# A change to a kernel

A Trainium2 kernel in raw Bass. Each change is traced through the code before it is run; then its result is given, and at the end why.

## The inputs

The reference program's inputs, by name, type and shape:

~~~text
x: float32 [6250, 64]
src: int32 [206250]
dst: int32 [206250]
edge_attr_16: float32 [206250, 16]
edge_attr_32: float32 [206250, 32]
L0_gnn_W1: float32 [80, 64]
L0_gnn_b1: float32 [64]
L0_gnn_Wres: float32 [64, 64]
L0_gnn_bres: float32 [64]
L1_gnn_Wq0: float32 [64, 64]
L1_gnn_bq0: float32 [64]
L1_gnn_Wk0: float32 [64, 64]
L1_gnn_bk0: float32 [64]
L1_gnn_Wv0: float32 [64, 64]
L1_gnn_bv0: float32 [64]
L1_gnn_We0: float32 [32, 64]
L1_gnn_Ws0: float32 [64, 64]
L1_gnn_bs0: float32 [64]
L1_gnn_Wq1: float32 [64, 64]
L1_gnn_bq1: float32 [64]
L1_gnn_Wk1: float32 [64, 64]
L1_gnn_bk1: float32 [64]
L1_gnn_Wv1: float32 [64, 64]
L1_gnn_bv1: float32 [64]
L1_gnn_We1: float32 [32, 64]
L1_gnn_Ws1: float32 [64, 64]
L1_gnn_bs1: float32 [64]
L1_gnn_Wq2: float32 [64, 64]
L1_gnn_bq2: float32 [64]
L1_gnn_Wk2: float32 [64, 64]
L1_gnn_bk2: float32 [64]
L1_gnn_Wv2: float32 [64, 64]
L1_gnn_bv2: float32 [64]
L1_gnn_We2: float32 [32, 64]
L1_gnn_Ws2: float32 [64, 64]
L1_gnn_bs2: float32 [64]
L1_gnn_prelu_a: float32 []
~~~

## The kernel

This version passes the check below. Parts that the changes do not touch are left out, as marked.

~~~python
import numpy as np
from contextlib import ExitStack
import concourse.bass as bass
from concourse import mybir
F32 = mybir.dt.float32
I32 = mybir.dt.int32
I16 = mybir.dt.int16
BF16 = mybir.dt.bfloat16
ALU = mybir.AluOpType
ACT = mybir.ActivationFunctionType
AX = mybir.AxisListType
BIG = 2.0 ** 99
EPS = 1e-5
T = 8
BE = 128 * T
BIAS = 6
W = 42
SL = 4
# ... lines 19 to 27 left out
        self.peel = (self.blocks - 3) % 3
        self.smax = W + self.blocks + -(-(n + 1) // W) + 3 + 3
        assert self.idle + W <= self.nc and self.smax <= 512
class At:
    def __init__(self, i, c):
        self.i, self.c = i, c
    def __add__(self, d):
        return At(self.i, self.c + d)
    def __sub__(self, d):
        return At(self.i, self.c - d)
    @property
    def slot(self):
        return self.c % 3
    def times(self, k, add):
        return self.i * k + (self.c // 3 * k + add)
    def value(self):
        return self.i * 3 + self.c
# ... lines 45 to 48 left out
def build(nc, z, a, ctx):
    B, NCOL, NT, SM = z.blocks, z.nc, z.tiles, z.smax
    N = z.n
    def sb(name, shape, dt=F32):
        return ctx.enter_context(nc.sbuf_tensor(name, shape, dt))
    def pb(name, shape, dt=F32):
        return ctx.enter_context(nc.psum_tensor(name, shape, dt))
    def sem(name):
        return ctx.enter_context(nc.semaphore(name))
    XR = sb("XR", [128, NT, 64])
    WK = sb("WK", [128, NT, 64])
    hT = sb("hT", [65, NCOL])
# ... lines 61 to 72 stand in the diff
    cmat = sb("cmat", [128, W])
    cmb = sb("cmb", [128, W], BF16)
    idb = sb("idb", [128, 128], BF16)
    e0 = sb("e0", [64, 1])
    f0 = sb("f0", [128, 1])
# ... lines 78 to 95 left out
    stg = sb("stg", [128, SL, 4, 192])
    stq = sb("stq", [128, SL, 4, 192], BF16)
    rq = sb("rq", [128, SL, 4, 64])
    Gall = sb("Gall", [128, 3 * T * 128])
    G = [Gall[:, 128 * T * u:128 * T * u + 128 * T].rearrange("p (j c) -> p j c", c=128) for u in range(3)]
# ... lines 101 to 131 left out
    pE = [pb(f"pE{u}", [128, T * 64]) for u in range(3)]
    pY = pb("pY", [128, 512])
    pQ = pb("pQ", [128, 512])
    pS = pb("pS", [128, 512])
    pG = pb("pG", [128, 512])
# ... lines 137 to 142 left out
        return nc.dram_tensor(name, shape, dt, kind="Internal").ap()
    PT = dram("PT", [NCOL, 192], BF16)
    D16 = dram("D16", [B, BE], I16)
    KV = [dram(f"KV{l}", [NCOL, 128]) for l in range(3)]
    QT = [dram(f"QT{l}", [NCOL, 192], BF16) for l in range(3)]
    def place(names):
        return {n: k + 1 for k, n in enumerate(names)}
    def row(v, m):
        return v.rearrange("(a m) -> a m", a=1) if m else v
    s_w = sem("weights_landed")
    s_x = sem("x_landed")
    s_fl = sem("firsts_landed")
    s_dw = sem("dst_landed")
    s_dn = sem("narrow_dst_stored")
    s_o = sem("out_landed")
    su_V, su_P, su_G = sem("setup_V"), sem("setup_P"), sem("setup_G")
# ... lines 159 to 165 left out
                + [f"flg{u}" for u in range(3)] + [f"one{u}" for u in range(3)])
    pSP = place(["t0", "d0", "t1", "d1", "f0", "s0", "s1", "g0", "g1"])
    pSG = place(["ident0", "cmat0", "e00", "ones", "ident", "cmat", "e0", "row", "iota", "hone", "acc"])
    idle = float(z.idle)
    def sync_setup(e):
# ... lines 171 to 190 stand in the diff
    def scalar_setup(e):
        e.dma_start(fl[:, 0, :], a["dst_first"]).then_inc(s_fl, 16)
        e.dma_start(fl[:, 1, :], a["dst_last"]).then_inc(s_fl, 16)
    def pool_setup(e):
        e.memset(ident[:, :], 0.0).then_inc(su_G, 1)
# ... lines 196 to 199 left out
        e.affine_select(out=ident[:, :], in_=ident[:, :], compare_op=ALU.not_equal, fill=1.0,
                        base=0, pattern=[[-1, 128]], channel_multiplier=1).then_inc(su_G, 1)
        e.affine_select(out=cmat[:, :], in_=cmat[:, :], compare_op=ALU.not_equal, fill=1.0,
                        base=-127, pattern=[[128, W]], channel_multiplier=1).then_inc(su_G, 1)
# ... lines 204 to 208 left out
        e.memset(hT[64:65, :], 1.0).then_inc(su_G, 1)
        e.wait_ge(su_G, pSG["hone"])
        e.memset(acc[:, :], 0.0).then_inc(su_G, 1)
    def vector_setup(e):
# ... lines 213 to 216 left out
        e.tensor_copy(idb[:, :], ident[:, :]).then_inc(su_V, 1)
# ... lines 218 to 220 left out
        e.tensor_tensor(wi[:, 0, :], fl[:, 1, :], fl[:, 0, :], ALU.subtract).then_inc(su_V, 1)
# ... lines 222 to 224 left out
        e.tensor_scalar(wi[:, 1, :], wf[:, 0, :], 1.0 / W, None, ALU.mult).then_inc(su_V, 1)
# ... lines 226 to 228 left out
        e.scalar_tensor_tensor(wf[:, 0, :], wf[:, 1, :], -float(W), wf[:, 0, :], ALU.mult, ALU.add).then_inc(su_V, 1)
        e.wait_ge(su_V, pSV["rest"])
        e.tensor_scalar(wf[:, 2, :], wf[:, 0, :], 0.0, None, ALU.is_lt).then_inc(su_V, 1)
        e.tensor_scalar(wf[:, 3, :], wf[:, 0, :], float(W), None, ALU.is_ge).then_inc(su_V, 1)
# ... lines 233 to 237 left out
        e.tensor_tensor(pe_[:, 0, 0:B], wf[:, 1, :], wf[:, 3, :], ALU.add).then_inc(su_V, 1)
        e.wait_ge(su_V, pSV["windows"])
        e.tensor_tensor(pe_[:, 0, 0:B], pe_[:, 0, 0:B], wf[:, 2, :], ALU.subtract).then_inc(su_V, 1)
        e.wait_ge(su_V, pSV["fix"])
        e.tensor_scalar(pe_[:, 0, 0:B], pe_[:, 0, 0:B], 1.0, None, ALU.add).then_inc(su_V, 1)
        e.wait_ge(su_V, pSV["windows1"])
        e.tensor_tensor_scan(pe_[:, 1, 1:B + 1], pe_[:, 3, 0:B], pe_[:, 0, 0:B], 0.0,
                             ALU.mult, ALU.add).then_inc(su_V, 1)
        e.wait_ge(su_V, pSV["scan"])
        e.scalar_tensor_tensor(pe_[:, 2, 0:B], pe_[:, 1, 0:B], -float(W), flf[:, 0, :],
                               ALU.mult, ALU.add).then_inc(su_V, 1)
        e.wait_ge(su_V, pSV["delta"])
        e.tensor_tensor(pe_[:, 0, 0:B - 1], pe_[:, 2, 1:B], pe_[:, 2, 0:B - 1], ALU.subtract).then_inc(su_V, 1)
# ... lines 251 to 253 left out
        e.tensor_copy(pcol[0:HB, :, :], pQ[0:HB, 0:4].rearrange("p (a b) -> p a b", a=2)).then_inc(su_V, 1)
        e.tensor_copy(f0[:, :], pQ[:, 4:5]).then_inc(su_V, 1)
        e.wait_ge(su_V, pSV["pcol"])
        for k in range(2):
            e.tensor_scalar(cmp_[0:HB, k, :], iof[0:HB, :], pcol[0:HB, 0, k:k + 1], None,
                            ALU.is_ge).then_inc(su_V, 1)
            e.tensor_scalar(dlh[0:HB, k, :], ones[0:HB, :], pcol[0:HB, 1, k:k + 1], None,
                            ALU.mult).then_inc(su_V, 1)
        e.wait_ge(su_P, pSP["g1"])
        e.wait_ge(su_V, pSV["f0"])
        e.scalar_tensor_tensor(bf[:, :], iof[:, :], float(W), pG[:, 0:SM], ALU.mult, ALU.add).then_inc(su_V, 1)
        e.wait_ge(su_V, pSV["base"])
        e.tensor_scalar(bf[:, :], bf[:, :], f0[:, 0:1], idle, ALU.add, ALU.min).then_inc(su_V, 1)
        e.tensor_scalar(cmp_[:, 0, :], pS[:, 0:SM], float(B), idle, ALU.is_ge, ALU.mult).then_inc(su_V, 1)
# ... lines 268 to 271 left out
        e.tensor_scalar(tbl[:, 0, :], pS[:, 0:SM], float(B - 1), None, ALU.min).then_inc(su_V, 1)
        e.tensor_scalar(n3[:, 0, :], iof[0:1, :], 3.0, 4.0 + z.peel, ALU.mult, ALU.add).then_inc(su_V, 1)
# ... lines 274 to 276 left out
        e.tensor_reduce(n3[:, 1, 0:1], n3[:, 0, :], AX.X, ALU.add).then_inc(su_V, 1)
# ... lines 278 to 289 left out
        e.tensor_scalar(pmf[:, 1:2], pmf[:, 0:1], float(W), -float(W), ALU.is_ge, ALU.mult).then_inc(su_V, 1)
        e.tensor_scalar(pmf[:, 2:3], pmf[:, 0:1], 2.0 * W, -float(W), ALU.is_ge, ALU.mult).then_inc(su_V, 1)
        e.wait_ge(su_V, pSV["row2"])
        e.tensor_tensor(pmf[:, 3:4], pmf[:, 1:2], pmf[:, 2:3], ALU.add).then_inc(su_V, 1)
        e.wait_ge(su_V, pSV["row12"])
        e.tensor_tensor(pmf[:, 0:1], pmf[:, 0:1], pmf[:, 3:4], ALU.add).then_inc(su_V, 1)
        e.tensor_scalar(cmp_[:, 1, 0:W + 1], iof[:, 0:W + 1], 3.0, None, ALU.mult).then_inc(su_V, 1)
        e.wait_ge(su_V, pSV["thirds"])
        e.tensor_scalar(cmp_[:, 1, 0:W + 1], cmp_[:, 1, 0:W + 1], pmf[:, 4:5], None, ALU.is_le).then_inc(su_V, 1)
        e.wait_ge(su_V, pSV["below"])
        e.tensor_reduce(pmf[:, 4:5], cmp_[:, 1, 0:W + 1], AX.X, ALU.add).then_inc(su_V, 1)
        e.wait_ge(su_V, pSV["third"])
        e.tensor_scalar(bfp[:, :], bf[:, :], pmf[:, 4:5], -1.0, ALU.add, ALU.add).then_inc(su_V, 1)
# ... lines 303 to 309 left out
    def tensor_setup(e):
        e.wait_ge(su_V, pSV["step0"])
        e.wait_ge(su_G, pSG["iota"])
        for k in range(2):
            e.matmul(pQ[0:HB, k:k + 1], pe_[:, 1, 1 + k:B + 1:2], ones[0:1, 0:1],
                     start=True, stop=True).then_inc(su_P, 1)
            e.matmul(pQ[0:HB, 2 + k:3 + k], pe_[:, 0, k:B:2], ones[0:1, 0:1],
                     start=True, stop=True).then_inc(su_P, 1)
        e.matmul(pQ[:, 4:5], ones[0:1, :], flf[:, 0, 0:1], start=True, stop=True).then_inc(su_P, 1)
        e.wait_ge(su_V, pSV["dlh1"])
        for k in range(2):
            e.matmul(pS[:, 0:SM], ones[0:HB, :], cmp_[0:HB, k, :],
                     start=k == 0, stop=k == 1).then_inc(su_P, 1)
        for k in range(2):
            e.matmul(pG[:, 0:SM], dlh[0:HB, k, :], cmp_[0:HB, k, :],
                     start=k == 0, stop=k == 1).then_inc(su_P, 1)
    NG = -(-NT // 4)
# ... lines 327 to 348 stand in the diff
        elif tables:
            rounds = [([c] if c < NG else [], [c - 1] if 1 <= c <= NG else [], [c - 2] if c >= 2 else [])
# ... lines 351 to 388 stand in the diff
            for n, (fo, co, ta) in enumerate(rounds):
                if folds:
                    for c in fo:
                        fold_P(e, c)
                if norm:
# ... lines 394 to 435 stand in the diff
            for n, (fo, co, ta) in enumerate(rounds):
                if norm:
                    for c in co:
                        columns_A(e, c)
                    if fo:
                        ts = slice(4 * fo[0], min(4 * fo[-1] + 4, NT))
# ... lines 442 to 484 stand in the diff
                e.wait_ge(s, v)
            for n, (fo, co, ta) in enumerate(rounds):
                if folds:
                    for c in fo:
# ... lines 489 to 523 stand in the diff
            if folds:
                e.wait_ge(own["V"], pV[end_V, fo[-1]])
            e.tensor_reduce(st[:, 0, ts], XR[:, ts, :], AX.X, ALU.add).then_inc(own["V"], 1)
            e.wait_ge(own["V"], pV["sum", n])
            e.tensor_scalar(st[:, 0, ts], st[:, 0, ts], 1.0 / 64, None, ALU.mult).then_inc(own["V"], 1)
            e.wait_ge(own["V"], pV["mean", n])
            e.tensor_tensor(WK[:, ts, :], XR[:, ts, :], wide[0], ALU.subtract).then_inc(own["V"], 1)
            e.wait_ge(own["V"], pV["cen", n])
            e.tensor_tensor(SQ[:, ts, :], WK[:, ts, :], WK[:, ts, :], ALU.mult).then_inc(own["V"], 1)
            e.wait_ge(own["V"], pV["sq", n])
            e.tensor_reduce(st[:, 1, ts], SQ[:, ts, :], AX.X, ALU.add).then_inc(own["V"], 1)
            e.wait_ge(own["V"], pV["ssq", n])
            e.tensor_scalar(st[:, 1, ts], st[:, 1, ts], 1.0 / 64, EPS, ALU.mult, ALU.add).then_inc(own["V"], 1)
            e.wait_ge(own["A"], pA["std", n])
# ... lines 538 to 557 stand in the diff
        H, C = heads, 64 // heads
        scale = 1.0 / float(np.sqrt(np.float32(C)))
        att = kind == "att"
        AR = 64 + H
        if att:
            order = {
                "V": ["B fhi", "B fm", "B flo", "B cr", "A kj", "A vj", "A prod", "A alpha", "B X", "B Mhi", "B Mm",
                      "B Mlo", "B df", "Z cont", "Z last", "A flag", "Z O", "B d1", "B d", "C facc", "C acc",
                      "A scan", "Z OT", "B vals"],
# ... lines 567 to 569 left out
        else:
            order = {
                "V": ["C acc", "Z O", "Z OT"],
# ... lines 573 to 576 left out
        prog = {k: sem(f"{name}_{k}") for k in "VPA"}
        s_i = [sem(f"{name}_i{u}") for u in range(3)]
        s_e = [sem(f"{name}_e{u}") for u in range(3)]
        s_l = [sem(f"{name}_l{u}") for u in range(3)]
        s_g = [sem(f"{name}_g{u}") for u in range(3)] if att else None
        s_d = None if att else [sem(f"{name}_d{u}") for u in range(3)]
# ... lines 583 to 587 left out
        def val(k, o, s):
            t4 = s + (BIAS - lead[stage[k][o]])
            return t4.times(3 * K[k], 0) + (t4.c % 3) * K[k] + pos[k][o] + 1
        def after(e, k, o, s):
            e.wait_ge(prog[k], val(k, o, s))
        def hold(e):
            e.sem_inc(spare, 1)
        def ge16(e, sems, per, s):
            e.wait_ge(sems[s.slot], s.times(16 * per, 16 * per))
# ... lines 597 to 617 left out
        def v_cont(e, s):
            u, before = s.slot, (s - 1).slot
# ... lines 620 to 761 left out
        def p_Mn(e, s, j):
# ... lines 763 to 768 left out
            lhs = cmb[:, :] if j == T else Ob[u][:, j, :]
# ... lines 770 to 902 left out
        def tensor_step(e, t, on):
            pP = prog["P"]
            zt, at, bt, ct = t + 2, t + 1, t, t - 1
            if not att:
                if "A" in on:
                    p_e0(e, at).then_inc(pP, 1)
                else:
                    missing(e, "P", t, "e", "e")
                if "B" in on:
                    for j in range(T - 1):
                        p_agg(e, bt, j)
                    p_agg(e, bt, T - 1).then_inc(pP, 1)
                else:
                    missing(e, "P", t, "agg7", "agg7")
                if "A" in on:
                    for j in range(T - 1):
                        p_q(e, at, j)
                    p_q(e, at, T - 1).then_inc(pP, 1)
# ... lines 921 to 923 left out
            if "B" in on:
                p_Fb(e, bt).then_inc(pP, 1)
# ... lines 926 to 928 left out
                p_Mn(e, bt, T).then_inc(pP, 1)
            else:
                missing(e, "P", t, "Fb", "Mn")
            if "A" in on:
                for j in range(T - 1):
                    p_q(e, at, j)
                p_q(e, at, T - 1).then_inc(pP, 1)
            else:
                missing(e, "P", t, "q", "q")
            if "C" in on:
# ... lines 939 to 941 left out
                p_agg(e, ct, 3).then_inc(pP, 1)
                for j in range(4, T - 1):
                    p_agg(e, ct, j)
                p_agg(e, ct, T - 1).then_inc(pP, 1)
            else:
                missing(e, "P", t, "agg3", "agg7")
            if "A" in on:
                p_aT(e, at).then_inc(pP, 1)
            else:
                missing(e, "P", t, "aT", "aT")
            if "B" in on:
                for j in range(T - 1):
                    p_Me(e, bt, j)
                p_Me(e, bt, T - 1).then_inc(pP, 1)
            else:
                missing(e, "P", t, "Me", "Me")
            if "Z" in on:
                p_e0(e, zt)
                p_e1(e, zt).then_inc(pP, 1)
            else:
                missing(e, "P", t, "e", "e")
        def scalar_step(e, t, on):
            pA = prog["A"]
            zt, at, bt = t + 2, t + 1, t
            if "A" in on:
                a_tb(e, at).then_inc(pA, 1)
            else:
                missing(e, "A", t, "tb", "tb")
            if "B" in on:
                a_fb(e, bt).then_inc(pA, 1)
                a_fbw(e, bt).then_inc(pA, 1)
            else:
                missing(e, "A", t, "fb", "fbw")
            if "Z" in on:
                a_lb(e, zt).then_inc(pA, 1)
            else:
                missing(e, "A", t, "lb", "lb")
            if "B" in on:
                a_w(e, bt).then_inc(pA, 1)
            else:
                missing(e, "A", t, "w", "w")
            if "Z" in on:
                a_Ob(e, zt).then_inc(pA, 1)
# ... lines 985 to 989 left out
            e.sem_inc(prog["A"], (BIAS - 2) * K["A"])
# ... lines 991 to 1007 left out
        def count_of(e):
            return e.value_load(ntr[0:1, 0:1], min_val=1, max_val=(SM - 3 - z.peel) // 3)
# ... lines 1010 to 1014 left out
            e.sem_inc(prog["V"], (BIAS - 2) * K["V"])
# ... lines 1016 to 1029 left out
        def tensor(e, begin):
            for s, v in begin:
                e.wait_ge(s, v)
            e.sem_inc(prog["P"], (BIAS - 2) * K["P"])
# ... lines 1034 to 1039 left out
            with e.Fori(0, n) as i:
                for c in range(1 + z.peel, 4 + z.peel):
                    tensor_step(e, At(i, c), "ZABC")
            tensor_step(e, At(n, 1 + z.peel), "ABC")
            tensor_step(e, At(n, 2 + z.peel), "BC")
            tensor_step(e, At(n, 3 + z.peel), "C")
            e.wait_ge(prog["P"], val_end("P", n))
            hold(e)
        def scalar(e, begin):
            for s, v in begin:
                e.wait_ge(s, v)
            e.sem_inc(prog["A"], (BIAS - 2) * K["A"])
            n = count_of(e)
# ... lines 1053 to 1055 left out
            for c in range(1, 1 + z.peel):
                scalar_step(e, At(0, c), "ZABC")
            with e.Fori(0, n) as i:
                for c in range(1 + z.peel, 4 + z.peel):
                    scalar_step(e, At(i, c), "ZABC")
            scalar_step(e, At(n, 1 + z.peel), "ABC")
            scalar_step(e, At(n, 2 + z.peel), "BC")
            scalar_step(e, At(n, 3 + z.peel), "C")
            e.wait_ge(prog["A"], val_end("A", n))
# ... lines 1065 to 1100 stand in the diff
            if att:
                for k in range(3):
                    e.dma_start(qw[u][W * k:W * k + W, :],
                                qtab[bass.ds(base, W), 64 * k:64 * k + 64]).then_inc(s_l[u], 16)
            else:
                e.dma_start(qw[u][0:3 * W, :],
                            qtab[bass.ds(base, W), :].rearrange("n (k c) -> (n k) c", k=3)).then_inc(s_l[u], 16)
            if att:
                after(e, "A", "tb", s - 3)
                hold(e)
# ... lines 1111 to 1143 stand in the diff
            hold(e)
            after(e, "V", "vj", s - 3)
            hold(e)
            for j in range(T):
# ... lines 1148 to 1173 stand in the diff
    bfp_V = sem("att_rows_V")
    Mb_V = sem("Mb_ready_V")
    full = N // 128
    stores = len([1 for c0, c1 in parts if min(4 * c1, full) > 4 * c0]) + (1 if N % 128 else 0)
    block = ctx.enter_context(nc.Block())
# ... lines 1179 to 1191 stand in the diff
            if t1 > t0:
                e.dma_start(a["out"][128 * t0:128 * t1, :].rearrange("(t p) c -> p t c", p=128),
                            XR[:, t0:t1, :]).then_inc(s_o, 16)
        if N % 128:
            e.dma_start(a["out"][128 * full:N, :], XR[0:N % 128, full, :]).then_inc(s_o, 16)
        e.wait_ge(s_o, 16 * stores)
# ... lines 1198 to 1207 stand in the diff
        scalar_setup(e)
        first["A"](e, [])
        mean_pass["A"](e, [tables_in, (s_dn, 16)])
        mean_end["A"](e, [])
        for l in range(3):
            att_pass[l]["A"](e, [(Mb_V, l + 1)])
            att_end[l]["A"](e, [])
    @block.vector
    def _(e):
        vector_setup(e)
        e.wait_ge(su_V, len(pSV))
        first["V"](e, [(s_x, 16)])
        mean_pass["V"](e, [(su_G, pSG["acc"]), first["done"]["V"]])
        e.tensor_scalar(bfp[:, :], bf[:, :], pmf[:, 0:1], None, ALU.add).then_inc(bfp_V, 1)
        e.memset(df[:, :], 0.0).then_inc(fold_V, 1)
        mean_end["V"](e, [(fold_V, 1)])
        for l in range(3):
            e.memset(Mb[:, :], BIG).then_inc(Mb_V, 1)
            att_pass[l]["V"](e, [before[l]["done"]["G"], before[l]["done"]["V"], (Mb_V, l + 1), (bfp_V, 1)])
            e.memset(df[:, :], 0.0).then_inc(fold_V, 1)
            att_end[l]["V"](e, [(fold_V, l + 2)])
    @block.tensor
    def _(e):
        tensor_setup(e)
        first["P"](e, [(su_G, pSG["hone"]), (s_w, W_ALL)])
        mean_pass["P"](e, [(s_w, W_ALL), first["done"]["V"], first["done"]["A"], (su_V, len(pSV))])
# ... lines 1234 to 1286 left out
~~~

## The check

Each version is built for the chip and then run in the instruction-level simulator with its race detector on. The run must end, and the outputs must be finite and agree with the reference within bounds. A version can fail by a data race, a semaphore race, a deadlock, NaN or inf, wrong values, a read of memory that it has not written, or a refusal by the build. The simulator fills memory that was never written with NaN and refuses most reads of bytes that still belong to an earlier tile.

## Change 1, to the kernel above

~~~diff
--- before.py
+++ after.py
@@ -61,12 +61,9 @@
     acc = sb("acc", [66, NCOL])
     SQ = sb("SQ", [128, NT, 64])
     st = sb("st", [128, 4, NT])
-    w1 = sb("w1", [65, 64])
-    wr = sb("wr", [65, 64])
     bd16 = sb("bd16", [128, T * 64])
-    wkvq = sb("wkvq", [65, 3, 192])
+    wn = sb("wn", [65, 4, 256])
     bd32 = sb("bd32", [128, 3, 256])
-    wskip = sb("wskip", [65, 3, 64])
     pra = sb("pra", [128, 1])
     dn = sb("dn", [128, 2, 4, 2])
     ident = sb("ident", [128, 128])
@@ -171,20 +168,18 @@
         e.dma_start(dwide, a["dr"].rearrange("b j p -> (b j p)").rearrange("(p c) -> p c", p=128)).then_inc(s_dw, 16)
         e.dma_start(XR[:, :, :], a["x"].rearrange("(t p) c -> p t c", p=128)).then_inc(s_x, 16)
         e.wait_ge(su_V, pSV["bd32"])
-        e.dma_start(w1[0:64, :], a["W1"][0:64, :]).then_inc(s_w, 16)
-        e.dma_start(w1[64:65, :], row(a["b1"], 1)).then_inc(s_w, 16)
-        e.dma_start(wr[0:64, :], a["Wres"]).then_inc(s_w, 16)
-        e.dma_start(wr[64:65, :], row(a["bres"], 1)).then_inc(s_w, 16)
+        e.dma_start(wn[0:64, 0, 128:192], a["W1"][0:64, :]).then_inc(s_w, 16)
+        e.dma_start(wn[64:65, 0, 128:192], row(a["b1"], 1)).then_inc(s_w, 16)
+        e.dma_start(wn[0:64, 0, 192:256], a["Wres"]).then_inc(s_w, 16)
+        e.dma_start(wn[64:65, 0, 192:256], row(a["bres"], 1)).then_inc(s_w, 16)
         for j in range(T):
             e.dma_start(bd16[16 * j:16 * j + 16, 64 * j:64 * j + 64], a["W1"][64:80, :]).then_inc(s_w, 16)
         for l in range(3):
-            for m, c in enumerate("kvq"):
-                e.dma_start(wkvq[0:64, l, 64 * m:64 * m + 64], a[f"W{c}{l}"]).then_inc(s_w, 16)
-                e.dma_start(wkvq[64:65, l, 64 * m:64 * m + 64], row(a[f"b{c}{l}"], 1)).then_inc(s_w, 16)
+            for m, c in enumerate("kvqs"):
+                e.dma_start(wn[0:64, l + 1, 64 * m:64 * m + 64], a[f"W{c}{l}"]).then_inc(s_w, 16)
+                e.dma_start(wn[64:65, l + 1, 64 * m:64 * m + 64], row(a[f"b{c}{l}"], 1)).then_inc(s_w, 16)
             for j in range(4):
                 e.dma_start(bd32[32 * j:32 * j + 32, l, 64 * j:64 * j + 64], a[f"We{l}"]).then_inc(s_w, 16)
-            e.dma_start(wskip[0:64, l, :], a[f"Ws{l}"]).then_inc(s_w, 16)
-            e.dma_start(wskip[64:65, l, :], row(a[f"bs{l}"], 1)).then_inc(s_w, 16)
         e.wait_ge(su_V, pSV["narrow"])
         e.dma_start(D16.rearrange("b m -> (b m)").rearrange("(p c) -> p c", p=128), dnarrow).then_inc(s_dn, 16)
         e.dma_start(pra[:, :], a["prelu"].rearrange("(a m) -> a m", a=1).to_broadcast([128, 1])).then_inc(s_w, 16)
@@ -327,22 +322,25 @@
     tiles_of = [min(4, NT - 4 * c) for c in range(NG)]
     PART = 4
     parts = [(c, min(c + PART, NG)) for c in range(0, NG, PART)]
-    s_t = [sem(f"tables_landed{k}") for k in range(SL)]
-    stored = [0] * SL
-    def node_phase(name, kind, l, H, weights, lhs_n, kv, qt):
+    s_kv = [sem(f"kv_landed{k}") for k in range(SL)]
+    s_qt = [sem(f"q_landed{k}") for k in range(SL)]
+    kv_stored, qt_stored = [0] * SL, [0] * SL
+    def node_phase(name, kind, w, H, kv, qt):
         own = {k: sem(f"{name}_{k}") for k in "VPAG"}
         norm = kind in ("first", "mean")
         folds = kind != "first"
         tables = kind != "last"
         rows = 64 + H
         func = ACT.Relu if norm else ACT.Copy
-        per = (1 if kv is None else 2) * 16
-        landed = [{}, list(stored)]
-        if tables:
-            for c in range(NG):
-                landed[0][c] = landed[1][c % SL]
-                landed[1][c % SL] += per
-            stored[:] = landed[1]
+        kv_landed, qt_landed = list(kv_stored), list(qt_stored)
+        before_kv, before_qt = {}, {}
+        for c in range(NG if tables else 0):
+            before_qt[c] = qt_landed[c % SL]
+            qt_landed[c % SL] += 16
+            if kv is not None:
+                before_kv[c] = kv_landed[c % SL]
+                kv_landed[c % SL] += 16
+        kv_stored[:], qt_stored[:] = kv_landed, qt_landed
         if norm:
             rounds = [(range(*parts[n]) if n < len(parts) else (), range(*parts[n - 1]) if n else (),
                        range(*parts[n - 1]) if n else ()) for n in range(len(parts) + 1)]
@@ -351,38 +349,51 @@
                       for c in range(NG + 2)]
         else:
             rounds = [(range(*p), (), ()) for p in parts]
+        late = range(NG) if kv is not None else ()
         fold_V = ["den", "rcp", "avg", "val"] + {"mid": ["neg", "act"]}.get(kind, ["xr"])
         end_V = fold_V[-1]
         norm_V = ["sum", "mean", "cen", "sq", "ssq", "var", "rstd", "nrm"]
+        col_bank = (pE[2], pY)
+        kv_bank = (pE[0], pE[1])
+        q_bank = (pQ, pE[0] if kv is None else pE[2])
+        q_P, q_A, q_V = ["qs"], ["qf", "sk", "hi"], ["rr", "mi", "lo"]
         oV, oP, oA, oG = [], [], [], []
         for n, (fo, co, ta) in enumerate(rounds):
             if folds:
                 oG += [("clr", c) for c in fo]
                 for c in fo:
-                    oP += [("ftr", c, j) for j in range(tiles_of[c])] + [("fmm", c, j) for j in range(tiles_of[c])]
+                    oP += [("ftr", c)]
                     oV += [(o, c) for o in fold_V]
             if norm:
                 for c in co:
-                    oP += [("tr", c, j) for j in range(tiles_of[c])]
+                    oP += [("tr", c)]
                     oA += [("col", c)]
                 if fo:
                     oV += [(o, n) for o in norm_V]
                     oA += [("std", n)]
             for c in ta:
-                oP += [("mm", c, j) for j in range(tiles_of[c])]
-                oA += [("ev", c, h) for h in range(0, tiles_of[c], 2)] + [("hi", c)]
-                oV += [(o, c) for o in ("rr", "mi", "lo")]
+                if kv is not None:
+                    oP += [("mm", c)]
+                    oA += [("ev", c)]
+                else:
+                    oP += [(o, c) for o in q_P]
+                    oA += [(o, c) for o in q_A]
+                    oV += [(o, c) for o in q_V]
             if tables and not norm:
                 for c in co:
-                    oP += [("tr", c, j) for j in range(tiles_of[c])]
+                    oP += [("tr", c)]
                     oA += [("col", c)]
+        for c in late:
+            oP += [(o, c) for o in q_P]
+            oA += [(o, c) for o in q_A]
+            oV += [(o, c) for o in q_V]
         pV, pP, pA, pG_ = place(oV), place(oP), place(oA), place(oG)
-        def end_P(what, c):
-            return pP[what, c, tiles_of[c] - 1]
         def round_of(c):
             return next(n for n, r in enumerate(rounds) if c in r[0])
         def cells(c):
             return slice(4 * c, 4 * c + tiles_of[c])
+        def cover(c, j):
+            return slice(512 * c + 128 * j, 512 * c + 128 * j + 128)
         def tensor(e, ready):
             for s, v in ready:
                 e.wait_ge(s, v)
@@ -394,42 +405,48 @@
                     for c in co:
                         columns_P(e, c)
                 for c in ta:
-                    rows_P(e, c)
+                    if kv is not None:
+                        rows_P(e, c)
+                    else:
+                        query_P(e, c)
                 if tables and not norm:
                     for c in co:
                         columns_P(e, c)
+            for c in late:
+                query_P(e, c)
         def fold_P(e, c):
-            u = c % 2
-            ra, rb = (pS, pG)[u], (pQ, pY)[u]
-            lhs = wr[:, :] if kind == "mean" else wskip[:, l, :]
+            ra = (pS, pG)[c % 2]
             if c >= 2:
-                e.wait_ge(own["V"], pV["val", c - 2])
+                e.wait_ge(own["V"], pV["avg", c - 2])
             for j in range(tiles_of[c]):
-                cols = slice(512 * c + 128 * j, 512 * c + 128 * j + 128)
-                e.transpose(ra[:, rows * j:rows * j + rows], acc[0:rows, cols],
-                            ident[0:rows, 0:rows]).then_inc(own["P"], 1)
-            for j in range(tiles_of[c]):
-                cols = slice(512 * c + 128 * j, 512 * c + 128 * j + 128)
-                e.matmul(rb[:, 64 * j:64 * j + 64], hT[:, cols], lhs, start=True, stop=True).then_inc(own["P"], 1)
+                p = e.transpose(ra[:, rows * j:rows * j + rows], acc[0:rows, cover(c, j)], ident[0:rows, 0:rows])
+            p.then_inc(own["P"], 1)
         def columns_P(e, c):
             if norm:
                 e.wait_ge(own["V"], pV["nrm", round_of(c)])
             else:
                 e.wait_ge(own["V"], pV[end_V, c])
-            if c:
-                e.wait_ge(own["A"], pA["col", c - 1])
+            if c >= 2:
+                e.wait_ge(own["A"], pA["col", c - 2])
             for j in range(tiles_of[c]):
-                e.transpose(pE[2][0:64, 128 * j:128 * j + 128], WK[:, 4 * c + j, :],
-                            ident[:, :]).then_inc(own["P"], 1)
+                p = e.transpose(col_bank[c % 2][0:64, 128 * j:128 * j + 128], WK[:, 4 * c + j, :], ident[:, :])
+            p.then_inc(own["P"], 1)
         def rows_P(e, c):
             e.wait_ge(own["A"], pA["col", c])
-            for h in range(0, tiles_of[c], 2):
-                if c:
-                    e.wait_ge(own["A"], pA["ev", c - 1, h])
-                for j in range(min(2, tiles_of[c] - h)):
-                    e.matmul(pE[h // 2][:, lhs_n * j:lhs_n * j + lhs_n],
-                             hT[:, 512 * c + 128 * (h + j):512 * c + 128 * (h + j) + 128],
-                             weights, start=True, stop=True).then_inc(own["P"], 1)
+            if c >= 2:
+                e.wait_ge(own["A"], pA["ev", c - 2])
+            for j in range(tiles_of[c]):
+                p = e.matmul(kv_bank[c % 2][:, 128 * j:128 * j + 128], hT[:, cover(c, j)], wn[:, w, 0:128],
+                             start=True, stop=True)
+            p.then_inc(own["P"], 1)
+        def query_P(e, c):
+            e.wait_ge(own["A"], pA["col", c])
+            if c >= 2:
+                e.wait_ge(own["A"], pA["sk", c - 2])
+            for j in range(tiles_of[c]):
+                p = e.matmul(q_bank[c % 2][:, 128 * j:128 * j + 128], hT[:, cover(c, j)], wn[:, w, 128:256],
+                             start=True, stop=True)
+            p.then_inc(own["P"], 1)
         def scalar(e, ready):
             for s, v in ready:
                 e.wait_ge(s, v)
@@ -442,43 +459,51 @@
                         e.wait_ge(own["V"], pV["var", n])
                         e.activation(st[:, 2, ts], st[:, 1, ts], ACT.Sqrt).then_inc(own["A"], 1)
                 for c in ta:
-                    rows_A(e, c)
+                    if kv is not None:
+                        rows_A(e, c)
+                    else:
+                        query_A(e, c)
                 if tables and not norm:
                     for c in co:
                         columns_A(e, c)
+            for c in late:
+                query_A(e, c)
         def columns_A(e, c):
-            e.wait_ge(own["P"], end_P("tr", c))
+            e.wait_ge(own["P"], pP["tr", c])
             e.activation(hT[0:64, 512 * c:512 * c + 128 * tiles_of[c]],
-                         pE[2][0:64, 0:128 * tiles_of[c]], func).then_inc(own["A"], 1)
+                         col_bank[c % 2][0:64, 0:128 * tiles_of[c]], func).then_inc(own["A"], 1)
         def rows_A(e, c):
-            g = c % SL
-            if landed[0][c]:
-                e.wait_ge(s_t[g], landed[0][c])
+            g, m = c % SL, tiles_of[c]
+            if before_kv[c]:
+                e.wait_ge(s_kv[g], before_kv[c])
+            e.wait_ge(own["P"], pP["mm", c])
+            e.activation(stg[:, g, 0:m, 0:128], kv_bank[c % 2][:, 0:128 * m].rearrange("p (t c) -> p t c", t=m),
+                         ACT.Copy).then_inc(own["A"], 1)
+        def query_A(e, c):
+            g, m = c % SL, tiles_of[c]
+            both = q_bank[c % 2][:, 0:128 * m].rearrange("p (t c) -> p t c", t=m)
             if c >= SL:
                 e.wait_ge(own["V"], pV["lo", c - SL])
-            for h in range(0, tiles_of[c], 2):
-                m = min(2, tiles_of[c] - h)
-                e.wait_ge(own["P"], pP["mm", c, h + m - 1])
-                e.activation(stg[:, g, h:h + m, 0:lhs_n],
-                             pE[h // 2][:, 0:lhs_n * m].rearrange("p (t c) -> p t c", t=m),
-                             ACT.Copy).then_inc(own["A"], 1)
-            e.wait_ge(own["A"], pA["hi", c] - 1)
-            e.activation(stq[:, g, 0:tiles_of[c], 0:64], stg[:, g, 0:tiles_of[c], lhs_n - 64:lhs_n],
-                         ACT.Copy).then_inc(own["A"], 1)
+            e.wait_ge(own["P"], pP["qs", c])
+            e.activation(stg[:, g, 0:m, 128:192], both[:, :, 0:64], ACT.Copy).then_inc(own["A"], 1)
+            e.activation(SQ[:, cells(c), :], both[:, :, 64:128], ACT.Copy).then_inc(own["A"], 1)
+            if before_qt[c]:
+                e.wait_ge(s_qt[g], before_qt[c])
+            e.wait_ge(own["A"], pA["qf", c])
+            e.activation(stq[:, g, 0:m, 0:64], stg[:, g, 0:m, 128:192], ACT.Copy).then_inc(own["A"], 1)
         def sync(e):
+            if kv is not None:
+                for c in range(NG):
+                    e.wait_ge(own["A"], pA["ev", c])
+                    e.dma_start(kv[512 * c:512 * c + 128 * tiles_of[c], :].rearrange("(t p) c -> p t c", p=128),
+                                stg[:, c % SL, 0:tiles_of[c], 0:128]).then_inc(s_kv[c % SL], 16)
             for c in range(NG):
-                g = c % SL
-                cover = slice(512 * c, 512 * c + 128 * tiles_of[c])
-                if kv is not None:
-                    e.wait_ge(own["A"], pA["hi", c] - 1)
-                    e.dma_start(kv[cover, :].rearrange("(t p) c -> p t c", p=128),
-                                stg[:, g, 0:tiles_of[c], 0:128]).then_inc(s_t[g], 16)
                 e.wait_ge(own["V"], pV["lo", c])
-                e.dma_start(qt[cover, :].rearrange("(t p) c -> p t c", p=128),
-                            stq[:, g, 0:tiles_of[c], :]).then_inc(s_t[g], 16)
+                e.dma_start(qt[512 * c:512 * c + 128 * tiles_of[c], :].rearrange("(t p) c -> p t c", p=128),
+                            stq[:, c % SL, 0:tiles_of[c], :]).then_inc(s_qt[c % SL], 16)
         def pool(e):
             for c in range(NG):
-                e.wait_ge(own["P"], end_P("ftr", c))
+                e.wait_ge(own["P"], pP["ftr", c])
                 e.memset(acc[:, 512 * c:512 * c + 128 * tiles_of[c]], 0.0).then_inc(own["G"], 1)
         def vector(e, ready):
             for s, v in ready:
@@ -489,35 +514,36 @@
                         fold_V_ops(e, c)
                 if norm and fo:
                     norm_V_ops(e, n, fo)
-                for c in ta:
-                    rows_V(e, c)
+                if kv is None:
+                    for c in ta:
+                        query_V(e, c)
+            for c in late:
+                query_V(e, c)
         def fold_V_ops(e, c):
             m, u = tiles_of[c], c % 2
-            ra, rb = (pS, pG)[u], (pQ, pY)[u]
-            pr = ra[:, 0:rows * m].rearrange("p (t c) -> p t c", c=rows)
+            pr = (pS, pG)[u][:, 0:rows * m].rearrange("p (t c) -> p t c", c=rows)
             den = dn[:, u, 0:m, 0:H]
-            val, tmp, xr = WK[:, cells(c), :], SQ[:, cells(c), :], XR[:, cells(c), :]
-            skip = rb[:, 0:64 * m].rearrange("p (t c) -> p t c", c=64)
-            e.wait_ge(own["P"], end_P("fmm", c))
+            val, skip, xr = WK[:, cells(c), :], SQ[:, cells(c), :], XR[:, cells(c), :]
+            e.wait_ge(own["P"], pP["ftr", c])
             e.tensor_scalar(den, pr[:, :, 64:64 + H], 1.0 if kind == "mean" else 1e-16, None,
                             ALU.max if kind == "mean" else ALU.add).then_inc(own["V"], 1)
             e.wait_ge(own["V"], pV["den", c])
             e.reciprocal(den, den).then_inc(own["V"], 1)
             e.wait_ge(own["V"], pV["rcp", c])
             e.tensor_tensor(
-                tmp.rearrange("p t (h c) -> p t h c", h=H), pr[:, :, 0:64].rearrange("p t (h c) -> p t h c", h=H),
+                val.rearrange("p t (h c) -> p t h c", h=H), pr[:, :, 0:64].rearrange("p t (h c) -> p t h c", h=H),
                 den.unsqueeze(3).to_broadcast([128, m, H, 64 // H]), ALU.mult).then_inc(own["V"], 1)
             e.wait_ge(own["V"], pV["avg", c])
-            e.tensor_tensor(val, tmp, skip, ALU.add).then_inc(own["V"], 1)
+            e.tensor_tensor(val, val, skip, ALU.add).then_inc(own["V"], 1)
             e.wait_ge(own["V"], pV["val", c])
             if kind == "mean":
                 e.scalar_tensor_tensor(xr, val, 0.0, xr, ALU.max, ALU.add).then_inc(own["V"], 1)
             elif kind == "last":
                 e.tensor_tensor(xr, xr, val, ALU.add).then_inc(own["V"], 1)
             else:
-                e.tensor_scalar(tmp, val, 0.0, pra[:, 0:1], ALU.min, ALU.mult).then_inc(own["V"], 1)
+                e.tensor_scalar(skip, val, 0.0, pra[:, 0:1], ALU.min, ALU.mult).then_inc(own["V"], 1)
                 e.wait_ge(own["V"], pV["neg", c])
-                e.scalar_tensor_tensor(val, val, 0.0, tmp, ALU.max, ALU.add).then_inc(own["V"], 1)
+                e.scalar_tensor_tensor(val, val, 0.0, skip, ALU.max, ALU.add).then_inc(own["V"], 1)
         def norm_V_ops(e, n, fo):
             ts = slice(4 * fo[0], min(4 * fo[-1] + 4, NT))
             wide = [st[:, k, ts].unsqueeze(2).to_broadcast([128, ts.stop - ts.start, 64]) for k in range(4)]
@@ -538,20 +564,20 @@
             e.reciprocal(st[:, 3, ts], st[:, 2, ts]).then_inc(own["V"], 1)
             e.wait_ge(own["V"], pV["rstd", n])
             e.tensor_tensor(WK[:, ts, :], WK[:, ts, :], wide[3], ALU.mult).then_inc(own["V"], 1)
-        def rows_V(e, c):
+        def query_V(e, c):
             g, m4 = c % SL, tiles_of[c]
-            src = stg[:, g, 0:m4, lhs_n - 64:lhs_n]
             hi, lo, mi = (stq[:, g, 0:m4, 64 * k:64 * k + 64] for k in range(3))
             rr = rq[:, g, 0:m4, :]
             e.wait_ge(own["A"], pA["hi", c])
-            e.tensor_tensor(rr, src, hi, ALU.subtract).then_inc(own["V"], 1)
+            e.tensor_tensor(rr, stg[:, g, 0:m4, 128:192], hi, ALU.subtract).then_inc(own["V"], 1)
             e.wait_ge(own["V"], pV["rr", c])
             e.tensor_copy(mi, rr).then_inc(own["V"], 1)
             e.wait_ge(own["V"], pV["mi", c])
             e.tensor_tensor(lo, rr, mi, ALU.subtract).then_inc(own["V"], 1)
         done = {k: (own[k], len(o)) for k, o in zip("VPAG", (oV, oP, oA, oG))}
         part_end = [pV[end_V, c1 - 1] if folds else 0 for c0, c1 in parts]
-        return dict(V=vector, P=tensor, A=scalar, G=pool, S=sync, done=done, tables=list(zip(s_t, stored)),
+        return dict(V=vector, P=tensor, A=scalar, G=pool, S=sync, done=done,
+                    kv_tables=list(zip(s_kv, kv_stored)), q_tables=list(zip(s_qt, qt_stored)),
                     parts=[(own["V"], v) for v in part_end])
     spare = sem("spare")
     def edge_pass(name, kind, l, heads, qtab, kvtab, eat):
@@ -1065,36 +1091,35 @@
             hold(e)
         def block_of(e, s):
             return e.value_load(tbl[0:1, 0, bass.ds(s.value(), 1)], min_val=0, max_val=B - 1)
+        def fresh(s):
+            return isinstance(s.i, int) and s.c < 3
         def load_ids(e, s, b=None):
             u = s.slot
             b = block_of(e, s) if b is None else b
-            if att:
+            if att and not fresh(s):
                 after(e, "V", "cont", s - 2)
-                if not (isinstance(s.i, int) and s.c < 3):
-                    hold(e)
-                    ge16(e, s_g, T, s - 3)
-            else:
+                hold(e)
+                ge16(e, s_g, T, s - 3)
+            elif not fresh(s):
                 after(e, "V", "O", s - 3)
                 hold(e)
             e.dma_start(sdn[u][:, :], a["sdn"][bass.ds(b, 1)].rearrange("a p c -> (a p) c")).then_inc(s_i[u], 16)
         def load_ea(e, s, b):
             u = s.slot
-            after(e, "P", "e", s - 3)
-            if not att:
-                hold(e)
+            if not fresh(s):
+                after(e, "P", "e", s - 3)
+                if not att:
+                    hold(e)
             e.dma_start(ea[u][:, 0:eat.shape[2]], eat[bass.ds(b, 1)].rearrange("a p c -> (a p) c")).then_inc(s_e[u], 16)
         def load_db(e, s, b):
             u = s.slot
-            after(e, "V", "OT", s - 3)
-            hold(e)
+            if not fresh(s):
+                after(e, "V", "OT", s - 3)
+                hold(e)
             e.dma_start(db[u][:, :], D16[bass.ds(b, 1), :].to_broadcast([128, T * 128])).then_inc((s_l if att else s_d)[u], 16)
-        def load_rest(e, s, b, edges=True):
-            u = s.slot
-            if edges:
-                load_ea(e, s, b)
+        def load_rows(e, s, b):
+            u = s.slot
             base = e.value_load(tbl[0:1, 1, bass.ds(s.value(), 1)], min_val=0, max_val=z.idle)
-            if att:
-                load_db(e, s, b)
             after(e, "P", "q", s - 3)
             if not att:
                 hold(e)
@@ -1111,33 +1136,53 @@
                 for h in range(2):
                     e.dma_start(dr[u][T * h:T * h + T, :],
                                 a["dr"][bass.ds(b, 1)].rearrange("a p c -> (a p) c")).then_inc(s_l[u], 16)
-        def every(e, begin, ready, f, do):
+        first_blocks = {}
+        def sync_edges(e, begin):
+            for s, v in begin:
+                e.wait_ge(s, v)
+            for c in range(3):
+                first_blocks[c] = block_of(e, At(0, c))
+            if att:
+                for c in range(3):
+                    load_ids(e, At(0, c), first_blocks[c])
+                for c in range(3):
+                    load_ea(e, At(0, c), first_blocks[c])
+                    load_db(e, At(0, c), first_blocks[c])
+            else:
+                for c in range(3):
+                    load_ea(e, At(0, c), first_blocks[c])
+        def sync_step(e, s):
+            b = block_of(e, s)
+            if att:
+                load_ids(e, s, b)
+                load_ea(e, s, b)
+                load_db(e, s, b)
+            else:
+                load_ea(e, s, b)
+            load_rows(e, s, b)
+        def sync(e, ready):
+            n = count_of(e)
+            for s, v in ready:
+                e.wait_ge(s, v)
+            for c in range(3):
+                load_rows(e, At(0, c), first_blocks[c])
+            for c in range(3, 3 + z.peel):
+                sync_step(e, At(0, c))
+            with e.Fori(0, n) as i:
+                for c in range(3 + z.peel, 6 + z.peel):
+                    sync_step(e, At(i, c))
+        def pool_step(e, s):
+            b = block_of(e, s)
+            load_ids(e, s, b)
+        def pool_ids(e, begin, ready):
             for s, v in begin:
                 e.wait_ge(s, v)
             n = count_of(e)
-            first = [block_of(e, At(0, c)) for c in range(3)]
-            for c in range(3):
-                f(e, At(0, c), first[c])
-            for s, v in ready:
-                e.wait_ge(s, v)
-            for c in range(3):
-                do(At(0, c), first[c], False)
-            for c in range(3, 3 + z.peel):
-                do(At(0, c), block_of(e, At(0, c)), True)
+            for c in range(3 + z.peel):
+                pool_step(e, At(0, c))
             with e.Fori(0, n) as i:
                 for c in range(3 + z.peel, 6 + z.peel):
-                    do(At(i, c), block_of(e, At(i, c)), True)
-        def sync(e, begin, ready):
-            def do(s, b, ids):
-                if ids and att:
-                    load_ids(e, s, b)
-                load_rest(e, s, b, ids or att)
-            every(e, begin, ready, load_ids if att else load_ea, do)
-        def pool_ids(e, begin, ready):
-            def do(s, b, ids):
-                if ids:
-                    load_ids(e, s, b)
-            every(e, begin, [], load_ids, do)
+                    pool_step(e, At(i, c))
         def gathers(e, s):
             u = s.slot
             ge16(e, s_i, 1, s)
@@ -1148,26 +1193,26 @@
                 e.indirect_dma_start(G[u][:, j, :], None, kvtab,
                                      bass.IndirectOffsetOnAxis(ap=sdn[u][:, j:j + 1], axis=0)).then_inc(s_g[u], 16)
         def pool(e, begin, ready):
+            n = count_of(e)
             for s, v in ready:
                 e.wait_ge(s, v)
-            n = count_of(e)
             for c in range(3 + z.peel):
                 gathers(e, At(0, c))
             with e.Fori(0, n) as i:
                 for c in range(3 + z.peel, 6 + z.peel):
                     gathers(e, At(i, c))
-        return dict(V=vector, P=tensor, A=scalar if att else scalar_mean, S=sync, G=pool if att else pool_ids)
-    first = node_phase("first", "first", 0, 1, w1[:, :], 64, None, PT)
+        return dict(V=vector, P=tensor, A=scalar if att else scalar_mean, S=sync, E=sync_edges, G=pool if att else pool_ids)
+    first = node_phase("first", "first", 0, 1, None, PT)
     mean_pass = edge_pass("m", "mean", 0, 1, PT, None, a["ea16"])
-    mean_end = node_phase("mean_end", "mean", 0, 1, wkvq[:, 0, :], 192, KV[0], QT[0])
+    mean_end = node_phase("mean_end", "mean", 1, 1, KV[0], QT[0])
     att_pass, att_end = [], []
     for l in range(3):
         H = 2 if l < 2 else 1
         att_pass.append(edge_pass(f"a{l}", "att", l, H, QT[l], KV[l], a["ea32"]))
         if l < 2:
-            att_end.append(node_phase(f"end{l}", "mid", l, H, wkvq[:, l + 1, :], 192, KV[l + 1], QT[l + 1]))
+            att_end.append(node_phase(f"end{l}", "mid", l + 2, H, KV[l + 1], QT[l + 1]))
         else:
-            att_end.append(node_phase("end2", "last", 2, H, None, 0, None, None))
+            att_end.append(node_phase("end2", "last", 0, H, None, None))
     before = [mean_end, att_end[0], att_end[1]]
     tables_in = (su_V, pSV["ntr"])
     fold_V = sem("fold_ready_V")
@@ -1179,13 +1224,13 @@
     @block.sync
     def _(e):
         sync_setup(e)
+        mean_pass["E"](e, [tables_in])
         first["S"](e)
-        mean_pass["S"](e, [tables_in], first["tables"] + [tables_in, (s_dn, 16)])
-        mean_end["S"](e)
+        mean_pass["S"](e, first["q_tables"] + [(s_dn, 16)])
         for l in range(3):
-            att_pass[l]["S"](e, [(fold_V, l + 1)], before[l]["tables"] + [tables_in])
-            if l < 2:
-                att_end[l]["S"](e)
+            att_pass[l]["E"](e, [(fold_V, l + 1), (s_dn, 16)])
+            before[l]["S"](e)
+            att_pass[l]["S"](e, before[l]["q_tables"])
         for (c0, c1), (s, v) in zip(parts, att_end[2]["parts"]):
             t0, t1 = 4 * c0, min(4 * c1, full)
             e.wait_ge(s, v)
@@ -1198,10 +1243,10 @@
     @block.gpsimd
     def _(e):
         pool_setup(e)
-        mean_pass["G"](e, [tables_in], first["tables"] + [tables_in, (s_dn, 16)])
+        mean_pass["G"](e, [tables_in], [(s_dn, 16)])
         mean_end["G"](e)
         for l in range(3):
-            att_pass[l]["G"](e, [], before[l]["tables"] + [tables_in])
+            att_pass[l]["G"](e, [], before[l]["kv_tables"] + [tables_in])
             att_end[l]["G"](e)
     @block.scalar
     def _(e):
~~~

### Trace

1. The diff, hunk by hunk.
   - Weights: `w1`, `wr`, `wkvq`, `wskip` become `wn` [65, 4, 256] in SBUF.
   - `sync_setup`: the same matrices land in slices of `wn`, counted on `s_w`.
   - `node_phase`: `s_t` splits into `s_kv` and `s_qt`. Banks become `col_bank` (pE[2], pY), `kv_bank` (pE[0], pE[1]) and `q_bank` (pQ, then pE[0] or pE[2]). A late query loop is added.
   - Tensor side: one increment per group; the skip matmul leaves `fold_P` and joins `query_P`.
   - Scalar side: `query_A` writes `stg` 128:192, `SQ` and `stq`.
   - Sync and Vector sides: kv stores precede q stores; the fold reads `SQ` as skip.
   - Edge pass: `fresh(s)` drops waits for blocks 0 to 2; `sync_edges` loads `sdn`, `ea`, `db` early.
   - Block bodies: `E` runs before the node phase's `S`; of the node phase's stores, gathers wait only for those in `kv_tables`.

2. Weight counts and space. Old DMAs on `s_w`: 4 + 8 + 3·(6+4+2) = 48, plus `pra`. New: 4 + 8 + 3·(8+4) = 48, plus `pra`. `W_ALL` therefore still matches. Per partition the old tensors take 256+256+2304+768 = 3584 bytes and `wn` takes 4096, a growth of 512 bytes. Rows 0:64 and 64 of all four `wn` planes are written except plane 0, columns 0:128. That part is read only by `rows_P` with w = 0, and the w = 0 phases have `kv` None. The NaN question closes.

3. Which weight meets which activations? `first` uses w=0 and forms hT·[W1|Wres]; the old `mean_end` fold used that same hT with `wr`. `mean_end` uses w=1, holding k, v, q, s of layer 0, and `end0` used `wskip[:, 0]`. Then w = 2 and 3 follow for layers 1 and 2. The values agree.

4. Is `SQ` overwritten before the fold reads it? In `first`, `query_A(c)` waits `qs`, which waits `col`, then `tr`, then `nrm`. By `nrm` the Vector engine has passed the `ssq` read of `SQ`. Round n norms part n while the query writes part n-1, so cells are disjoint. In `mean_end`, `val` reads all the cells before `sq` rewrites them, and late queries follow. In "mid", `act` reads `skip` last, and `tr` waits `pV[end_V, c]`. The producer side is closed by `query_V`, whose wait on `hi` counts the earlier `sk`.

5. PSUM banks. Could query 1 in pE[2] meet a column read there? Late `query_P` follows `rows_P(NG-1)`, which waited `col` of NG-1, so every column read is over. Columns c waits `col` c-2, kv c waits `ev` c-2, query c waits `sk` c-2, and fold c waits `avg` c-2; each matches a two-bank rotation. Setup's reads of pQ precede `first`'s query through `nrm`, since Vector waits `len(pSV)` beforehand. Each group is 4·128 fp32 = 2048 bytes, one bank. One increment on the last matmul is sound: the Trainium skill's TensorE page states that matmuls complete in program order.

6. Staging. For NG above 4, kv store 0 gives `s_kv[0]`=16, and `ev` 4 waits for 16. `hi` 4 waits `s_qt[0]`, and Vector writes `mi` and `lo` only after `hi`. `qf` 4 waits `lo` 0, which follows the read of `stg` by `rr`. One store per slot semaphore is in flight, so no wait can be met by a mixture of two stores.

7. Deadlock. Before `mean_end["S"]`, Sync waits `fold_V` 1, incremented before Vector enters `mean_end`. For l=1, Sync waits `fold_V` 2 after finishing the layer 0 loops. kv stores need only `ev`, and q stores come after them, as on ScalarE. The printed lines form no cycle.

8. Early `ea` and `db`. The dropped waits for blocks -3 to -1 meant that the consumer had entered the pass. `fold_V` now stands in: Vector's last blocks consumed what TensorE made from `ea`, and Vector itself is the engine named by the `OT` guard on `db`. `D16` is covered by `(s_dn, 16)`. These close.

9. Early `sdn` differs, because its guard is `after(e, "V", "cont", s - 2)`, not s - 3. For blocks 0 and 1 that names blocks -2 and -1, met when the pass starts. For block 2 it names block 0 of this same attention pass, a real event. Does the skipped wait protect anything?

10. `v_cont` begins `u, before = s.slot, (s - 1).slot`. A load of block s refills the slot of s-3, and `cont` of s-2 has `before` equal to the slot of s-3. That explains the distance 2: `cont` reads ids of the previous slot. For block 0, `(s - 1).slot` is -1 % 3 = 2. So `cont`(0) touches slot 2, the slot into which `load_ids(e, At(0, 2))` writes `sdn[2]`.

11. Old order: the `sdn[2]` DMA was issued after `cont`(0) completed. New order: `att and not fresh(s)` is false for c=2, so Sync issues it after only `fold_V` l+1 and `s_dn`. Vector reaches `cont`(0) after `before[l]["done"]`. Those counts include no wait on `s_i[2]`. ScalarE does wait for kv stores issued later by Sync; the Trainium skill's DMA page says that DMAs through the same engine are not ordered, and whether the full count of a later store shows the earlier `sdn[2]` load landed is left open here. The body of `v_cont` is left out, so the read of `sdn[before]` rests on its first line and on the guard.

12. Other places. Gathers keep their `vj` guard and wait for all final kv counts. The q row loads wait for all q counts. In a middle trip `fresh` is false and every guard is back. `first_blocks` are loaded after `tables_in`.

13. Weighing: node-phase banks, counts and values close. The one open place is block 2's early `sdn[2]` load against `cont`(0) in each attention pass, with no wait on `s_i[2]` ahead of `cont`(0). Numbers would probably survive, but a race detector should object. The expected first failure is a data race on SBUF, with doubt left by the unseen body.

Verdict before the run: it fails with a data race (chance of passing: 36 in 100).

### Result

The version passed the check.

## Why change 1 passed

A near version deadlocked:

~~~text
DeadlockException: Deadlock detected!
simulate(): machine quiescent with 33 timeline(s) still parked — deadlock:
  core 0 I-135: parked on SemWait { wait: SyncWait { sync_type: semaphore, id: 123, ant_name: Some("m_P"), wait_mode: sem_ge_imm, wait_value: Some(7), wait_reg: None }, receive_overhead_ns: 0 }
  core 0 I-2206: parked on SemWait { wait: SyncWait { sync_type: semaphore, id: 122, ant_name: Some("m_V"), wait_mode: sem_ge_imm, wait_value: Some(5), wait_reg: None }, receive_overhead_ns: 8 }
[cut]
~~~

From that version to this one:

~~~diff
--- before.py
+++ after.py
@@ -1092,13 +1092,14 @@
         def block_of(e, s):
             return e.value_load(tbl[0:1, 0, bass.ds(s.value(), 1)], min_val=0, max_val=B - 1)
+        def fresh(s):
+            return isinstance(s.i, int) and s.c < 3
         def load_ids(e, s, b=None):
             u = s.slot
             b = block_of(e, s) if b is None else b
-            if att:
+            if att and not fresh(s):
                 after(e, "V", "cont", s - 2)
-                if not (isinstance(s.i, int) and s.c < 3):
-                    hold(e)
-                    ge16(e, s_g, T, s - 3)
-            else:
+                hold(e)
+                ge16(e, s_g, T, s - 3)
+            elif not fresh(s):
                 after(e, "V", "O", s - 3)
                 hold(e)
@@ -1106,12 +1107,14 @@
         def load_ea(e, s, b):
             u = s.slot
-            after(e, "P", "e", s - 3)
-            if not att:
-                hold(e)
+            if not fresh(s):
+                after(e, "P", "e", s - 3)
+                if not att:
+                    hold(e)
             e.dma_start(ea[u][:, 0:eat.shape[2]], eat[bass.ds(b, 1)].rearrange("a p c -> (a p) c")).then_inc(s_e[u], 16)
         def load_db(e, s, b):
             u = s.slot
-            after(e, "V", "OT", s - 3)
-            hold(e)
+            if not fresh(s):
+                after(e, "V", "OT", s - 3)
+                hold(e)
             e.dma_start(db[u][:, :], D16[bass.ds(b, 1), :].to_broadcast([128, T * 128])).then_inc((s_l if att else s_d)[u], 16)
         def load_rows(e, s, b):
~~~

The easiest place to break is the move of `mean_pass["E"]` ahead of `first["S"]`. Sync now loads blocks 0 to 2 before issuing the stores that `first` needs. In `query_A`, group 4 waits for `before_qt[4]` = 16 on `s_qt[0]`, which only Sync's store raises.

The near version kept `after(e, "P", "e", s - 3)` in `load_ea`. For block 0 in the mean pass that is 2·3 + 0 + 1 = 7, the printed `m_P` wait. TensorE would meet it at pass entry with `(BIAS - 2) * K["P"]` = 4·3 = 12, but first waits for `first["done"]`. If NG exceeds 4, as the deadlock implies, the cycle is Sync, TensorE's entry, `first` on ScalarE and Vector, then Sync's store. The `m_V` wait for 5 fits Pool's `load_ids` at block 0 (3 + 1 + 1), likely a victim, since Vector never enters the pass.

`if not fresh(s):` removes these waits. Attention needs it too: `att_pass[l]["E"]` precedes `before[l]["S"]`. The deciding rule comes from the code: a wait before the stores may not depend on an event that needs them. Reuse across layers is ordered by `(fold_V, l + 1)`; for `ea`, the only buffer that Sync loads early in the mean pass, the printed lines show no earlier user.

The trace in hindsight. Step 11 turned a guard's distance into a race. It assumed that `cont`(0) reads `sdn[before]`, although `u, before = s.slot, (s - 1).slot` names only slots, and the body is left out. The checker reported no such race. Which line makes the early `sdn[2]` load safe is not shown, and the pass does not settle it for a chip.

Step 7 began at `mean_end["S"]` and never walked `mean_pass["E"](e, [tables_in])` before `first["S"](e)`. Step 8 stated that the dropped waits meant "the consumer had entered the pass", but asked only what they protected, not whether Sync could still afford them. Following `val` to 7, the entry increment of 12, `first["done"]` and `before_qt[4]` = 16 would have shown that their removal is necessary. Step 9's wait on `cont`(0) would likewise have blocked Sync before `before[l]["S"]`; that is not run separately.

To carry over. When loads move ahead of the stores on one queue, follow each wait they carry to its increment and check that it does not need those stores. Treat a removed wait both as lost protection and as a possible broken cycle.
